# A change to a kernel

A Trainium2 kernel in raw Bass. Each change is traced through the code before it is run; then its result is given, and at the end why.

## The inputs

From the reference program:

~~~python
kernel_name = 'mk_cond_seq_d1_seqx_r2_dfc1d5'
~~~

The reference program's inputs, by name, type and shape:

~~~text
x: float32 [64, 128, 1024]
cond_2048: float32 [64, 1024]
L0_cond_W_ada: float32 [2048, 1024]
L0_cond_b_ada: float32 [2048]
L0_cond_Wq: float32 [1024, 1024]
L0_cond_Wkd: float32 [256, 1024]
L0_cond_Wku: float32 [256, 256]
L0_cond_Wvu: float32 [256, 256]
L0_cond_Wo: float32 [1024, 1024]
~~~

## The kernel

This version passes the check below. Parts that the changes do not touch are left out, as marked.

~~~python
from contextlib import ExitStack
import concourse.bass as bass
from concourse import mybir
ALU = mybir.AluOpType
ACT = mybir.ActivationFunctionType
AX = mybir.AxisListType
F32 = mybir.dt.float32
F32R = mybir.dt.float32r
P = 128
HEAD = 64
HALF = HEAD // 2
KV = 4
# ... lines 13 to 27 stand in the diff
            return ctx.enter_context(nc.sbuf_tensor(name, shape, dt))
        def bank(name):
# ... lines 30 to 78 stand in the diff
        out_stored = sem("out_stored")
# ... lines 80 to 86 stand in the diff
        ckv_done = sem("ckv_done")
        ckvt_done = sem("ckvt_done")
        q_done = sem("q_done")
        kv_done = sem("kv_done")
        kt_done = sem("kt_done")
        qt_done = sem("qt_done")
        s_done = sem("s_done")
        pt_done = sem("pt_done")
        pv_done = sem("pv_done")
        out_done = sem("out_done")
# ... lines 97 to 102 left out
        h_lower = sem("h_lower")
        h_upper = sem("h_upper")
        h_hi = sem("h_hi")
        ht_ready = sem("ht_ready")
        ckv_ready = sem("ckv_ready")
        ckvt_ready = sem("ckvt_ready")
        q_times_table = sem("q_times_table")
        q_ready = sem("q_ready")
        k_times_table = sem("k_times_table")
        k_ready = sem("k_ready")
        kt_ready = sem("kt_ready")
        qt_ready = sem("qt_ready")
        v_ready = sem("v_ready")
        max_ready = sem("max_ready")
        exp_done = sem("exp_done")
        inv_ready = sem("inv_ready")
        probs_ready = sem("probs_ready")
        pt_ready = sem("pt_ready")
# ... lines 121 to 136 stand in the diff
        block = ctx.enter_context(nc.Block())
        @block.sync
        def _(sp):
            def load_x(b):
                if again(b):
                    sp.wait_ge(xt_done, 2 * b)
                sp.dma_start(xs[:, :], x[bass.ds(b, 1), :, :].rearrange("a t c -> (a t) c")
                             ).then_inc(x_loaded, 16)
            def load_chunk(n):
                slot, turn = n % RING, n // RING
                if turn:
                    old = n - RING
                    if old < ADA:
                        sp.wait_ge(ada_done, old + 1)
                    else:
                        sp.wait_ge(lo_split, old - ADA + 1)
                sp.dma_start(ring[:, slot, :], chunk_src(n)).then_inc(chunk_loaded[slot], 16)
            def chunk_src(n):
                if n < KD0:
# ... lines 156 to 166 stand in the diff
                load_chunk(n)
# ... lines 168 to 183 stand in the diff
                    load_x(i + 3)
                for n in range(2):
                    sp.wait_ge(out_added, 2 * i + n + 1)
                    sp.dma_start(out[bass.ds(i, 1), :, n * N2:(n + 1) * N2].rearrange("a t c -> (a t) c"),
                                 res[:, n * N2:(n + 1) * N2]).then_inc(out_stored, 16)
            slot(0, True, True)
            with sp.Fori(1, B - 3) as i:
                slot(i, True, True)
            slot(B - 3, True, True, third=False)
            slot(B - 2, True, False)
            slot(B - 1, False, False)
            sp.wait_ge(out_stored, 32 * B)
        @block.tensor
        def _(pe):
# ... lines 198 to 221 stand in the diff
                        mm = pe.matmul(bank_ap, stationary(s, k), moving(m, k),
                                       start=(k == 0 and (s, m) == PASSES[0]),
                                       stop=(k == n_k - 1 and (s, m) == PASSES[-1]))
                return mm
            def ckv_product(b):
                pe.wait_ge(ht_ready, 2 * b + 2)
                if again(b):
                    pe.wait_ge(v_ready, b)
                split_product(Cb[:, 0:LATENT], lambda s, k: ht[:, s, k, :],
                              lambda m, k: wkd[:, m, k, :], range(KC), KC).then_inc(ckv_done, 1)
            def q_product(b, n, ks):
                if again(b) and 0 in ks:
                    pe.wait_ge(qt_ready, 2 * (b - 1) + n + 1)
                mm = split_product(Q_BANK[n][:, :], lambda s, k: ht[:, s, k, :],
                                   lambda m, k: wq[:, m, k, n * N2:(n + 1) * N2], ks, KC)
                if KC - 1 in ks:
                    mm.then_inc(q_done, 1)
            def ckv_transposes(b):
                pe.wait_ge(ckv_ready, b + 1)
                if again(b):
                    pe.wait_ge(kt_ready, b)
                for k in range(KL):
                    mm = pe.transpose(D[:, k * P:(k + 1) * P], ckv[:, k * P:(k + 1) * P], ident[:, :])
# ... lines 245 to 253 stand in the diff
                    mm = pe.transpose(D[:, p * P:(p + 1) * P], k_nat[:, p * P:(p + 1) * P], ident[:, :])
                mm.then_inc(kt_done, 1)
            def q_transposes(b, n):
                pe.wait_ge(q_ready, 2 * b + n + 1)
                for j in range(4):
                    c = 4 * n + j
# ... lines 260 to 362 stand in the diff
            slot(B - 2, True, False)
            slot(B - 1, False, False)
        @block.scalar
        def _(act):
# ... lines 367 to 441 stand in the diff
            slot(B - 2, True, False)
            slot(B - 1, False, False)
        @block.vector
        def _(dve):
            def row_stats(b):
                dve.wait_ge(x_loaded, 16 * (b + 1))
                for n in range(2):
                    dve.bn_stats(stats[:, n, :], xs[:, n * N2:(n + 1) * N2]).then_inc(half_stats, 1)
            def mean_and_variance(b):
                dve.bn_aggr(mean_var[:, :], stats[:, :, :].rearrange("p a s -> p (a s)")
                            ).then_inc(mean_done, 1)
                dve.wait_ge(mean_done, b + 1)
                dve.tensor_scalar(var_eps[:, :], mean_var[:, 1:2], LN_EPS, None, ALU.add
                                  ).then_inc(var_ready, 1)
            def normalise(b):
# ... lines 457 to 480 stand in the diff
                    dve.wait_ge(q_done, 2 * b)
                for half in range(2):
                    if half == 0:
                        dve.wait_ge(h_lower, b + 1)
                    else:
                        dve.wait_ge(h_upper, b + 1)
                    ks = slice(4 * half, 4 * half + 4)
                    dve.tensor_copy(ht[:, 0, ks, :], h_st[:, ks, :]).then_inc(h_hi, 1)
                for half in range(2):
                    ks = slice(4 * half, 4 * half + 4)
                    dve.wait_ge(h_hi, 2 * b + half + 1)
                    dve.tensor_tensor(ht[:, 1, ks, :], h_st[:, ks, :], ht[:, 0, ks, :].bitcast(F32),
# ... lines 493 to 537 stand in the diff
                dve.tensor_tensor(yt[:, 1, p, :, :], Y_BANK[p][:, :].rearrange("p (j t) -> p j t", t=P),
                                  yt[:, 0, p, :, :].bitcast(F32), ALU.subtract).then_inc(y_ready, 1)
            def add_residual(b, n):
                dve.wait_ge(out_done, 2 * b + n + 1)
                if n == 0:
                    dve.wait_ge(res_loaded, 16 * (b + 1))
                cols = slice(n * N2, (n + 1) * N2)
                dve.tensor_tensor(res[:, cols], Y_BANK[n][:, :], res[:, cols], ALU.add
                                  ).then_inc(out_added, 1)
            row_stats(0)
            dve.wait_ge(half_stats, 2)
# ... lines 549 to 558 stand in the diff
            row_stats(1)
            dve.wait_ge(half_stats, 4)
            mean_and_variance(1)
            for n in range(Q0, O0):
# ... lines 563 to 577 stand in the diff
                if nxt2:
                    row_stats(i + 2)
                    dve.wait_ge(half_stats, 2 * i + 6)
                if nxt:
# ... lines 582 to 604 stand in the diff
            slot(0, True, True)
            with dve.Fori(1, B - 2) as i:
                slot(i, True, True)
            slot(B - 2, True, False)
            slot(B - 1, False, False)
        @block.gpsimd
        def _(pool):
            def inverse_deviation(b):
# ... lines 613 to 632 stand in the diff
                               base=0, pattern=[[-1, P]], channel_multiplier=1).then_inc(ident_ready, 1)
# ... lines 634 to 639 stand in the diff
            add_q(0, 1)
            def slot(i, nxt, nxt2):
                if nxt2:
                    inverse_deviation(i + 2)
                normalise_probs(i, 0)
                normalise_probs(i, 1)
                if nxt:
                    add_q(i + 1, 0)
                    add_k(i + 1)
                normalise_probs(i, 2)
                normalise_probs(i, 3)
                if nxt:
                    add_q(i + 1, 1)
            slot(0, True, True)
            with pool.Fori(1, B - 2) as i:
                slot(i, True, True)
            slot(B - 2, True, False)
            slot(B - 1, False, False)
def rope_tables(tokens):
    import numpy as np
    freqs = (np.float32(1.0) / np.float32(10000.0) ** (np.arange(0, HEAD, 2, dtype=np.float32)
# ... lines 661 to 669 stand in the diff
    from concourse.bass_utils import run_bass_kernel_spmd
    x = np.ascontiguousarray(inputs["x"])
    rows, tokens, width = x.shape
    tiles = width // P
    def by_pairs(w):
        return w.reshape(KV // 2, 2, PER_KV, HEAD, -1).transpose(0, 2, 1, 3, 4).reshape(width, -1)
    w_q = by_pairs(np.asarray(inputs["L0_cond_Wq"])).T
    w_o = by_pairs(np.asarray(inputs["L0_cond_Wo"]).T)
    w_kd = np.asarray(inputs["L0_cond_Wkd"]).T
    w_kv = np.concatenate([np.asarray(inputs["L0_cond_Wku"]).T, np.asarray(inputs["L0_cond_Wvu"]).T], axis=1)
    w_ada = np.asarray(inputs["L0_cond_W_ada"])
    per = width // LATENT
# ... lines 682 to 692 stand in the diff
    arrays = {n: np.ascontiguousarray(a) for n, a in arrays.items()}
    nc = bacc.Bacc("TRN2", target_bir_lowering=False, num_devices=1)
    args = [nc.dram_tensor(n, a.shape, mybir.dt.from_np(a.dtype), kind="ExternalInput").ap()
            for n, a in arrays.items()]
    args.append(nc.dram_tensor("out_y", x.shape, F32, kind="ExternalOutput").ap())
    adaln_gqa_attention(nc, *args)
    return run_bass_kernel_spmd(nc, [arrays], core_ids=[0]).results[0]["out_y"]
~~~

## The check

Each version is built for the chip and then run in the instruction-level simulator with its race detector on. The run must end, and the outputs must be finite and agree with the reference within bounds. A version can fail by a data race, a semaphore race, a deadlock, NaN or inf, wrong values, a read of memory that it has not written, or a refusal by the build. The simulator fills memory that was never written with NaN and refuses most reads of bytes that still belong to an earlier tile.

## Change 1, to the kernel above

~~~diff
--- before.py
+++ after.py
@@ -13,15 +13,17 @@
 PER_KV = 4
 LATENT = 256
 LN_EPS = 1e-5
-RING = 6
+RING = 4
 PASSES = ((0, 0), (0, 1), (1, 0))
+PARTS = 2
 def adaln_gqa_attention(nc: bass.Bass, x, cond_t, w_ada, b_ada, w_q, w_kd, w_kv, w_o, rope, out):
     B, T, C = x.shape
     KC = C // P
     KL = LATENT // P
     N2 = C // 2
     ADA = 2 * KC
-    assert T == P and N2 == 512 and KV * PER_KV * HEAD == C
+    assert T == P and N2 == 512 and KV * PER_KV * HEAD == C and B == HEAD
+    mod_dram = nc.dram_tensor("modulation", [P, B, ADA], F32, kind="Internal").ap()
     ctx = ExitStack()
     with ctx:
         def sb(name, shape, dt=F32):
@@ -30,49 +32,51 @@
             return ctx.enter_context(nc.psum_tensor(name, [P, 512], F32))
         def sem(name):
             return ctx.enter_context(nc.semaphore(name))
-        wq = sb("wq", [P, 2, KC, C], F32R)
-        wo = sb("wo", [P, 2, KC, C], F32R)
-        wkd = sb("wkd", [P, 2, KC, LATENT], F32R)
-        wkv = sb("wkv", [P, KL, 2 * LATENT])
+        wq = sb("wq", [P, PARTS, KC, C], F32R)
+        wo = sb("wo", [P, PARTS, KC, C], F32R)
+        wkd = sb("wkd", [P, PARTS, KC, LATENT], F32R)
+        wkv = sb("wkv", [P, PARTS, KL, 2 * LATENT], F32R)
         ident = sb("ident", [P, P])
-        tables = sb("tables", [P, 4, HEAD])
-        scale1 = sb("scale1", [P, KC, B])
-        shift = sb("shift", [P, KC, B])
-        bias = sb("bias", [P, ADA])
+        tables = sb("tables", [P, 2, HEAD])
         minus_half = sb("minus_half", [P, 1])
         xs = sb("xs", [P, C])
         stats = sb("stats", [P, 2, 6])
         mean_var = sb("mean_var", [P, 2])
         var_eps = sb("var_eps", [P, 1])
         rstd = sb("rstd", [P, 1])
-        ht = sb("ht", [P, 2, KC, P], F32R)
+        mod = sb("mod", [P, ADA])
+        ht = sb("ht", [P, PARTS, KC, P], F32R)
         q_nat = sb("q_nat", [P, C])
         h_st = q_nat[:, :].rearrange("p (k t) -> p k t", t=P)
-        q_rot = sb("q_rot", [P, N2])
-        qt = sb("qt", [P, KC, P])
-        ckv = sb("ckv", [P, LATENT])
-        ckvt = sb("ckvt", [P, KL, P])
+        turned = sb("turned", [P, N2])
+        ckv = turned[:, 0:LATENT]
+        ckvt = sb("ckvt", [P, PARTS, KL, P], F32R)
         k_nat = sb("k_nat", [P, LATENT])
-        k_rot = sb("k_rot", [P, LATENT])
-        kt = sb("kt", [P, 2, P])
+        kt = sb("kt", [P, PARTS, 2, 2 * P], F32R)
         v = sb("v", [P, LATENT])
         neg_max = sb("neg_max", [P, KV * PER_KV])
         sums = sb("sums", [P, KV * PER_KV])
         inv_sums = sb("inv_sums", [P, KV * PER_KV])
-        ring_ctx = ExitStack()
-        ring = ring_ctx.enter_context(nc.sbuf_tensor("ring", [P, RING, C], F32))
-        ring_ctx.close()
-        probs = sb("probs", [P, KV, PER_KV, P])
+        with ExitStack() as early:
+            cond = early.enter_context(nc.sbuf_tensor("cond", [P, KC, B], F32))
+            ada_nat = early.enter_context(nc.sbuf_tensor("ada_nat", [P, 2, N2], F32))
+            bias = early.enter_context(nc.sbuf_tensor("bias", [P, ADA], F32))
+        qt = sb("qt", [P, PARTS, KC, P], F32R)
+        with ExitStack() as early:
+            mod_all = early.enter_context(nc.sbuf_tensor("mod_all", [P, B, ADA], F32))
+        probs = sb("probs", [P, PER_KV, 2, P])
+        with ExitStack() as early:
+            ring = early.enter_context(nc.sbuf_tensor("ring", [P, RING, C], F32))
         pt = sb("pt", [P, 2, PER_KV * P])
-        yt = sb("yt", [P, 2, 2, PER_KV, P], F32R)
+        yt = sb("yt", [P, PARTS, 2, PER_KV, P], F32R)
         res = sb("res", [P, C])
         A, Bk, Cb, D, E, F, G, H = (bank(f"bank_{n}") for n in "abcdefgh")
         Q_BANK = (A, Bk)
         S_BANK = (E, F)
         Y_BANK = (G, H)
-        cond = qt[:, :, 0:B]
         const_loaded = sem("const_loaded")
-        kvw_loaded = sem("kvw_loaded")
+        mod_stored = sem("mod_stored")
+        mod_loaded = sem("mod_loaded")
         chunk_loaded = [sem(f"chunk_loaded{n}") for n in range(RING)]
         x_loaded = sem("x_loaded")
         res_loaded = sem("res_loaded")
@@ -80,7 +84,14 @@
         ident_zero = sem("ident_zero")
         ident_ready = sem("ident_ready")
         ada_done = sem("ada_done")
-        ada_read = sem("ada_read")
+        ada_copied = sem("ada_copied")
+        ada_turned = sem("ada_turned")
+        mod_biased = sem("mod_biased")
+        mod_ready = sem("mod_ready")
+        kt_zeroed = sem("kt_zeroed")
+        ckvt_hi = sem("ckvt_hi")
+        kt_hi = sem("kt_hi")
+        qt_hi = sem("qt_hi")
         hi_split = sem("hi_split")
         lo_split = sem("lo_split")
         xt_done = sem("xt_done")
@@ -121,16 +132,21 @@
         y_hi = sem("y_hi")
         y_ready = sem("y_ready")
         out_added = sem("out_added")
-        N_KD, N_Q, N_O = KC * LATENT // C, KC, KC
-        KD0, Q0, O0 = ADA, ADA + N_KD, ADA + N_KD + N_Q
+        N_KD, N_Q, N_KVW, N_O = KC * LATENT // C, KC, 1, KC
+        KD0, Q0 = ADA, ADA + N_KD
+        KVW0 = Q0 + N_Q
+        O0 = KVW0 + N_KVW
         CHUNKS = O0 + N_O
+        SPLIT_ALL = CHUNKS - ADA
         def split_of(n):
             if n < Q0:
                 per = C // LATENT
                 k = (n - KD0) * per
                 return lambda part: wkd[:, part, k:k + per, :].rearrange("p k n -> p (k n)")
+            if n < KVW0:
+                return lambda part: wq[:, part, n - Q0, :]
             if n < O0:
-                return lambda part: wq[:, part, n - Q0, :]
+                return lambda part: wkv[:, part, :, :].rearrange("p k n -> p (k n)")
             return lambda part: wo[:, part, n - O0, :]
         def again(b):
             return not (isinstance(b, int) and b == 0)
@@ -156,11 +172,13 @@
                     return w_ada[n, :, :]
                 if n < Q0:
                     return w_kd[n - KD0, :, :]
+                if n < KVW0:
+                    return w_q[n - Q0, :, :]
                 if n < O0:
-                    return w_q[n - Q0, :, :]
+                    return w_kv
                 return w_o[n - O0, :, :]
             load_x(0)
-            sp.dma_start(cond, cond_t).then_inc(const_loaded, 16)
+            sp.dma_start(cond[:, :, :], cond_t).then_inc(const_loaded, 16)
             sp.dma_start(bias[:, :], b_ada).then_inc(const_loaded, 16)
             sp.dma_start(tables[:, :, :], rope).then_inc(const_loaded, 16)
             for n in range(KD0):
@@ -168,16 +186,24 @@
             load_x(1)
             for n in range(KD0, O0):
                 load_chunk(n)
-            sp.dma_start(wkv[:, :, :], w_kv).then_inc(kvw_loaded, 16)
+            sp.wait_ge(mod_ready, 2)
+            sp.dma_start(mod_dram, mod_all[:, :, :]).then_inc(mod_stored, 16)
             for n in range(O0, CHUNKS):
                 load_chunk(n)
             load_x(2)
+            sp.wait_ge(mod_stored, 16)
+            def load_mod(b):
+                sp.wait_ge(h_lower, b)
+                sp.wait_ge(h_upper, b)
+                sp.dma_start(mod[:, :], mod_dram[:, bass.ds(b, 1), :].rearrange("p a m -> p (a m)")
+                             ).then_inc(mod_loaded, 16)
             def slot(i, nxt, nxt2, third=True):
+                if nxt2:
+                    load_mod(i + 2)
                 if again(i):
                     sp.wait_ge(out_stored, 32 * i)
                 else:
-                    sp.wait_ge(lo_split, CHUNKS - ADA)
-                    sp.wait_ge(hi_split, CHUNKS - ADA)
+                    sp.wait_ge(lo_split, SPLIT_ALL)
                 sp.dma_start(res[:, :], x[bass.ds(i, 1), :, :].rearrange("a t c -> (a t) c")
                              ).then_inc(res_loaded, 16)
                 if nxt2 and third:
@@ -198,24 +224,25 @@
             def x_transposes(b):
                 pe.wait_ge(xn_ready, b + 1)
                 for half in range(2):
-                    if again(b):
-                        if half == 0:
-                            pe.wait_ge(h_lower, b)
-                        else:
-                            pe.wait_ge(h_upper, b)
                     for k in range(4):
                         c = 4 * half + k
                         mm = pe.transpose(S_BANK[half][:, k * P:(k + 1) * P], xs[:, c * P:(c + 1) * P],
                                           ident[:, :])
                     mm.then_inc(xt_done, 1)
-            def adaln(m):
-                pe.wait_ge(chunk_loaded[m % RING], 16 * (m // RING + 1))
-                if m >= 2:
-                    pe.wait_ge(ada_read, m - 1)
-                for k in range(KC):
-                    mm = pe.matmul(Y_BANK[m % 2][:, 0:B], ring[:, m % RING, k * P:(k + 1) * P],
-                                   cond[:, k, :], start=(k == 0), stop=(k == KC - 1))
+            def adaln(n):
+                pe.wait_ge(chunk_loaded[n % RING], 16 * (n // RING + 1))
+                k = n % KC
+                for half in range(2):
+                    mm = pe.matmul(Y_BANK[n // KC][half * B:(half + 1) * B, :], cond[:, k, :],
+                                   ring[:, n % RING, half * N2:(half + 1) * N2],
+                                   start=(k == 0), stop=(k == KC - 1))
                 mm.then_inc(ada_done, 1)
+            def ada_transposes(a):
+                pe.wait_ge(ada_copied, a + 1)
+                for j in range(4):
+                    mm = pe.transpose(Q_BANK[a][:, j * P:(j + 1) * P], ada_nat[:, a, j * P:(j + 1) * P],
+                                      ident[:, :])
+                mm.then_inc(ada_turned, 1)
             def split_product(bank_ap, stationary, moving, ks, n_k):
                 for k in ks:
                     for s, m in PASSES:
@@ -245,9 +272,8 @@
                 mm.then_inc(ckvt_done, 1)
             def kv_product(b):
                 pe.wait_ge(ckvt_ready, b + 1)
-                for k in range(KL):
-                    mm = pe.matmul(Cb[:, :], ckvt[:, k, :], wkv[:, k, :], start=(k == 0), stop=(k == KL - 1))
-                mm.then_inc(kv_done, 1)
+                split_product(Cb[:, :], lambda s, k: ckvt[:, s, k, :], lambda m, k: wkv[:, m, k, :],
+                              range(KL), KL).then_inc(kv_done, 1)
             def k_transposes(b):
                 pe.wait_ge(k_ready, b + 1)
                 for p in range(2):
@@ -260,103 +286,101 @@
                     mm = pe.transpose(Q_BANK[n][:, j * P:(j + 1) * P], q_nat[:, c * P:(c + 1) * P],
                                       ident[:, :])
                 mm.then_inc(qt_done, 1)
-            def scores(b, p, after_exp):
+            def scores(b, p):
                 pe.wait_ge(qt_ready, 2 * b + p + 1)
                 if p == 0:
                     pe.wait_ge(kt_ready, b + 1)
-                    pe.wait_ge(h_lower, after_exp)
-                    pe.wait_ge(h_upper, after_exp)
                 else:
-                    pe.wait_ge(exp_done, 4 * b + 2)
+                    pe.wait_ge(pt_ready, 4 * b + 2)
                 for j in range(PER_KV):
-                    for side in range(2):
-                        rows = slice(side * HEAD, (side + 1) * HEAD)
-                        mm = pe.matmul(S_BANK[side][:, j * P:(j + 1) * P], qt[rows, 4 * p + j, :],
-                                       kt[rows, p, :], start=True, stop=True)
-                        if j == PER_KV - 1:
-                            mm.then_inc(s_done, 1)
-            def p_transposes(b, g):
-                pe.wait_ge(probs_ready, 4 * b + g + 1)
-                if g < 2:
-                    pe.wait_ge(exp_done, 4 * b + 4)
-                else:
-                    pe.wait_ge(pt_ready, 4 * b + g - 1)
-                for j in range(PER_KV):
-                    mm = pe.transpose(S_BANK[g % 2][:, j * P:(j + 1) * P], probs[:, g, j, :], ident[:, :])
-                mm.then_inc(pt_done, 1)
-            def pv_product(b, g):
-                pe.wait_ge(pt_ready, 4 * b + g + 1)
-                if g == 0:
+                    for s, m in PASSES:
+                        mm = pe.matmul(S_BANK[j // 2][:, (j % 2) * 2 * P:(j % 2 + 1) * 2 * P],
+                                       qt[:, s, 4 * p + j, :], kt[:, m, p, :],
+                                       start=((s, m) == PASSES[0]), stop=((s, m) == PASSES[-1]))
+                    if j % 2:
+                        mm.then_inc(s_done, 1)
+            def p_transposes(b, p):
+                pe.wait_ge(probs_ready, 4 * b + 2 * p + 2)
+                for side in range(2):
+                    for j in range(PER_KV):
+                        mm = pe.transpose(S_BANK[side][:, j * P:(j + 1) * P], probs[:, j, side, :],
+                                          ident[:, :])
+                    mm.then_inc(pt_done, 1)
+            def pv_product(b, p):
+                if p == 0:
                     pe.wait_ge(v_ready, b + 1)
-                if again(b) and g % 2 == 0:
-                    pe.wait_ge(out_added, 2 * b - 1 + g // 2)
-                elif g == 0:
-                    pe.wait_ge(ada_read, ADA)
-                rows = slice(g % 2 * HEAD, (g % 2 + 1) * HEAD)
-                pe.matmul(Y_BANK[g // 2][rows, :], v[:, g * HEAD:(g + 1) * HEAD], pt[:, g % 2, :],
-                          start=True, stop=True).then_inc(pv_done, 1)
-            def out_product(b, n):
-                for p in range(2):
-                    if n == 0:
-                        pe.wait_ge(y_ready, 2 * b + p + 1)
-                    mm = split_product(Y_BANK[n][:, :], lambda s, c: yt[:, s, c // 4, c % 4, :],
-                                       lambda m, c: wo[:, m, c, n * N2:(n + 1) * N2],
-                                       range(4 * p, 4 * p + 4), KC)
-                mm.then_inc(out_done, 1)
-            def project(b):
-                ckv_product(b)
-                q_product(b, 0, range(0, 4))
-                ckv_transposes(b)
-                q_product(b, 0, range(4, 8))
-                kv_product(b)
+                if again(b):
+                    pe.wait_ge(out_added, 2 * b - 1 + p)
+                for side in range(2):
+                    pe.wait_ge(pt_ready, 4 * b + 2 * p + side + 1)
+                    g = 2 * p + side
+                    pe.matmul(Y_BANK[p][side * HEAD:(side + 1) * HEAD, :], v[:, g * HEAD:(g + 1) * HEAD],
+                              pt[:, side, :], start=True, stop=True).then_inc(pv_done, 1)
+            def out_product(b, n, ks):
+                if n == 0 and ks[0] % 4 == 0:
+                    pe.wait_ge(y_ready, 2 * b + ks[0] // 4 + 1)
+                mm = split_product(Y_BANK[n][:, :], lambda s, c: yt[:, s, c // 4, c % 4, :],
+                                   lambda m, c: wo[:, m, c, n * N2:(n + 1) * N2], ks, KC)
+                if KC - 1 in ks:
+                    mm.then_inc(out_done, 1)
             pe.wait_ge(ident_ready, 1)
             x_transposes(0)
             pe.wait_ge(const_loaded, 48)
-            for m in range(ADA):
-                adaln(m)
-            pe.wait_ge(hi_split, N_KD)
+            for n in range(ADA):
+                adaln(n)
+            for a in range(2):
+                ada_transposes(a)
             pe.wait_ge(lo_split, N_KD)
             ckv_product(0)
+            pe.wait_ge(mod_ready, 2)
             for k in range(KC):
-                pe.wait_ge(hi_split, N_KD + k + 1)
                 pe.wait_ge(lo_split, N_KD + k + 1)
                 q_product(0, 0, [k])
             ckv_transposes(0)
             q_product(0, 1, range(KC))
-            pe.wait_ge(kvw_loaded, 16)
+            pe.wait_ge(lo_split, N_KD + N_Q + N_KVW)
             kv_product(0)
             k_transposes(0)
             q_transposes(0, 0)
             q_transposes(0, 1)
+            pe.wait_ge(h_lower, 1)
+            pe.wait_ge(h_upper, 1)
             x_transposes(1)
-            scores(0, 0, 2)
-            pe.wait_ge(hi_split, CHUNKS - ADA)
-            pe.wait_ge(lo_split, CHUNKS - ADA)
+            pe.wait_ge(h_lower, 2)
+            pe.wait_ge(h_upper, 2)
+            scores(0, 0)
             def slot(i, nxt, nxt2):
                 if nxt:
-                    project(i + 1)
-                scores(i, 1, None)
+                    ckv_product(i + 1)
+                    q_product(i + 1, 0, range(0, 4))
+                    ckv_transposes(i + 1)
+                    q_product(i + 1, 0, range(4, 8))
+                p_transposes(i, 0)
+                if nxt:
+                    kv_product(i + 1)
+                scores(i, 1)
+                pv_product(i, 0)
                 if nxt:
                     q_product(i + 1, 1, range(KC))
                     k_transposes(i + 1)
-                p_transposes(i, 0)
+                    q_transposes(i + 1, 0)
                 p_transposes(i, 1)
-                if nxt:
-                    q_transposes(i + 1, 0)
-                pv_product(i, 0)
+                if not again(i):
+                    pe.wait_ge(lo_split, SPLIT_ALL)
+                out_product(i, 0, range(0, 2))
                 pv_product(i, 1)
-                p_transposes(i, 2)
-                p_transposes(i, 3)
+                out_product(i, 0, range(2, 4))
                 if nxt:
                     q_transposes(i + 1, 1)
-                pv_product(i, 2)
-                pv_product(i, 3)
                 if nxt2:
                     x_transposes(i + 2)
-                out_product(i, 0)
-                out_product(i, 1)
-                if nxt:
-                    scores(i + 1, 0, i + 3 if nxt2 else B)
+                out_product(i, 0, range(4, 8))
+                out_product(i, 1, range(KC))
+                if nxt2:
+                    pe.wait_ge(h_lower, i + 3)
+                    pe.wait_ge(h_upper, i + 3)
+                if nxt:
+                    scores(i + 1, 0)
             slot(0, True, True)
             with pe.Fori(1, B - 2) as i:
                 slot(i, True, True)
@@ -367,75 +391,85 @@
             def split_hi(n):
                 act.wait_ge(chunk_loaded[n % RING], 16 * (n // RING + 1))
                 act.activation(split_of(n)(0), ring[:, n % RING, :], ACT.Copy).then_inc(hi_split, 1)
-            def exps(b, g):
-                act.wait_ge(max_ready, 4 * b + g + 1)
-                if again(b):
-                    act.wait_ge(pt_done, 4 * (b - 1) + g + 1)
-                    act.wait_ge(inv_ready, 2 * (b - 1) + g // 2 + 1)
-                for j in range(PER_KV):
-                    n = PER_KV * g + j
-                    ex = act.activation(probs[:, g, j, :], S_BANK[g % 2][:, j * P:(j + 1) * P], ACT.Exp,
+            def exps(b, e):
+                act.wait_ge(max_ready, 4 * b + e + 1)
+                if again(b) or e >= 2:
+                    act.wait_ge(pt_done, 4 * b + 2 * (e // 2))
+                if again(b):
+                    act.wait_ge(inv_ready, 2 * (b - 1) + e // 2 + 1)
+                for r in range(4):
+                    n = 4 * e + r
+                    ex = act.activation(probs[:, 2 * (e % 2) + r // 2, r % 2, :],
+                                        S_BANK[e % 2][:, r * P:(r + 1) * P], ACT.Exp,
                                         bias=neg_max[:, n:n + 1], accum_out=sums[:, n:n + 1])
                 ex.then_inc(exp_done, 1)
-            def copy_kt(b):
+            def split_kt_hi(b):
                 act.wait_ge(kt_done, b + 1)
-                act.activation(kt[:, :, :], D[:, 0:2 * P], ACT.Copy).then_inc(kt_ready, 1)
-            def copy_qt(b, n):
+                for side in range(2):
+                    rows = slice(side * HEAD, (side + 1) * HEAD)
+                    hi = act.activation(kt[rows, 0, :, side * P:(side + 1) * P],
+                                        D[rows, 0:2 * P].rearrange("d (p s) -> d p s", s=P), ACT.Copy)
+                hi.then_inc(kt_hi, 1)
+            def split_qt_hi(b, n):
                 act.wait_ge(qt_done, 2 * b + n + 1)
-                act.activation(qt[:, 4 * n:4 * n + 4, :], Q_BANK[n][:, :], ACT.Copy).then_inc(qt_ready, 1)
+                act.activation(qt[:, 0, 4 * n:4 * n + 4, :], Q_BANK[n][:, :], ACT.Copy).then_inc(qt_hi, 1)
             def copy_v(b):
                 act.wait_ge(k_times_table, b + 1)
                 if again(b):
                     act.wait_ge(pv_done, 4 * b)
                 act.activation(v[:, :], Cb[:, LATENT:2 * LATENT], ACT.Copy).then_inc(v_ready, 1)
-            def copy_pt(b, g):
-                act.wait_ge(pt_done, 4 * b + g + 1)
-                if again(b) or g >= 2:
-                    act.wait_ge(pv_done, 4 * b + g - 1)
-                act.activation(pt[:, g % 2, :], S_BANK[g % 2][:, :], ACT.Copy).then_inc(pt_ready, 1)
+            def copy_pt(b, p, side):
+                act.wait_ge(pt_done, 4 * b + 2 * p + side + 1)
+                if again(b) or p:
+                    act.wait_ge(pv_done, 4 * b + 2 * p + side - 1)
+                act.activation(pt[:, side, :], S_BANK[side][:, :], ACT.Copy).then_inc(pt_ready, 1)
             def split_y_hi(b, p):
                 act.wait_ge(pv_done, 4 * b + 2 * p + 2)
                 if again(b):
                     act.wait_ge(out_done, 2 * b)
                 act.activation(yt[:, 0, p, :, :], Y_BANK[p][:, :], ACT.Copy).then_inc(y_hi, 1)
-            def modulate_lower(b):
+            def modulate_lower(b, scale, shift):
                 act.wait_ge(xt_done, 2 * b + 1)
                 for k in range(4):
                     h = act.activation(h_st[:, k, :], E[:, k * P:(k + 1) * P], ACT.Identity,
-                                       scale=scale1[:, k, bass.ds(b, 1)], bias=shift[:, k, bass.ds(b, 1)])
+                                       scale=scale(k), bias=shift(k))
                 h.then_inc(h_lower, 1)
-            act.wait_ge(ada_read, ADA)
-            modulate_lower(0)
+            act.wait_ge(mod_ready, 2)
+            modulate_lower(0, lambda k: mod_all[:, 0, k:k + 1], lambda k: mod_all[:, 0, KC + k:KC + k + 1])
             for n in range(KD0, O0):
                 split_hi(n)
-            copy_kt(0)
-            copy_qt(0, 0)
-            copy_qt(0, 1)
+            act.wait_ge(kt_zeroed, 1)
+            split_kt_hi(0)
+            split_qt_hi(0, 0)
+            split_qt_hi(0, 1)
             copy_v(0)
             act.wait_ge(ht_ready, 2)
-            modulate_lower(1)
-            for n in range(O0, CHUNKS):
-                split_hi(n)
-            act.wait_ge(lo_split, CHUNKS - ADA)
+            modulate_lower(1, lambda k: mod_all[:, 1, k:k + 1], lambda k: mod_all[:, 1, KC + k:KC + k + 1])
+            act.wait_ge(mod_stored, 16)
             def slot(i, nxt, nxt2):
-                for g in range(KV):
-                    exps(i, g)
-                if nxt:
-                    copy_kt(i + 1)
-                copy_pt(i, 0)
-                copy_pt(i, 1)
-                if nxt:
-                    copy_qt(i + 1, 0)
-                copy_pt(i, 2)
-                copy_pt(i, 3)
+                exps(i, 0)
+                exps(i, 1)
+                if not again(i):
+                    for n in range(O0, CHUNKS):
+                        split_hi(n)
+                    act.wait_ge(lo_split, SPLIT_ALL)
+                copy_pt(i, 0, 0)
+                copy_pt(i, 0, 1)
+                exps(i, 2)
+                exps(i, 3)
                 split_y_hi(i, 0)
                 if nxt:
-                    copy_qt(i + 1, 1)
+                    split_kt_hi(i + 1)
+                    split_qt_hi(i + 1, 0)
+                copy_pt(i, 1, 0)
+                copy_pt(i, 1, 1)
                 split_y_hi(i, 1)
                 if nxt:
+                    split_qt_hi(i + 1, 1)
                     copy_v(i + 1)
                 if nxt2:
-                    modulate_lower(i + 2)
+                    act.wait_ge(mod_loaded, 16 * (i + 1))
+                    modulate_lower(i + 2, lambda k: mod[:, k:k + 1], lambda k: mod[:, KC + k:KC + k + 1])
             slot(0, True, True)
             with act.Fori(1, B - 2) as i:
                 slot(i, True, True)
@@ -457,24 +491,29 @@
                 dve.wait_ge(rstd_ready, b + 1)
                 dve.tensor_scalar(xs[:, :], xs[:, :], mean_var[:, 0:1], rstd[:, 0:1],
                                   ALU.subtract, ALU.mult).then_inc(xn_ready, 1)
-            def adaln_bias(m):
-                dve.wait_ge(ada_done, m + 1)
-                if m < KC:
-                    dve.tensor_scalar(scale1[:, m, :], Y_BANK[m % 2][:, 0:B], bias[:, m:m + 1], 1.0,
-                                      ALU.add, ALU.add).then_inc(ada_read, 1)
-                else:
-                    dve.tensor_scalar(shift[:, m - KC, :], Y_BANK[m % 2][:, 0:B], bias[:, m:m + 1], None,
-                                      ALU.add).then_inc(ada_read, 1)
+            def copy_ada(a):
+                dve.wait_ge(ada_done, KC * (a + 1))
+                dve.tensor_copy(ada_nat[:, a, :], Y_BANK[a][:, :]).then_inc(ada_copied, 1)
+            def add_ada_bias(a):
+                dve.wait_ge(ada_turned, a + 1)
+                place = mod_all[:, :, a * KC:(a + 1) * KC].rearrange("p b (h j) -> p h j b", h=2)
+                dve.tensor_tensor(place, Q_BANK[a][:, :].rearrange("p (j h b) -> p h j b", h=2, b=B),
+                                  bias[:, a * KC:(a + 1) * KC].rearrange("p (h j o) -> p h j o", h=2, o=1)
+                                  .broadcast_to([P, 2, 4, B]), ALU.add
+                                  ).then_inc(mod_biased if a == 0 else mod_ready, 1)
+                if a == 0:
+                    dve.wait_ge(mod_biased, 1)
+                    dve.tensor_scalar(mod_all[:, :, 0:KC], mod_all[:, :, 0:KC], 1.0, None, ALU.add
+                                      ).then_inc(mod_ready, 1)
             def split_lo(n):
                 dve.wait_ge(hi_split, n - ADA + 1)
                 dve.tensor_tensor(split_of(n)(1), ring[:, n % RING, :], split_of(n)(0).bitcast(F32),
                                   ALU.subtract).then_inc(lo_split, 1)
-            def modulate_upper(b):
+            def modulate_upper(b, scale, shift):
                 dve.wait_ge(xt_done, 2 * b + 2)
                 for k in range(4, 8):
                     h = dve.tensor_scalar(h_st[:, k, :], F[:, (k - 4) * P:(k - 3) * P],
-                                          scale1[:, k, bass.ds(b, 1)], shift[:, k, bass.ds(b, 1)],
-                                          ALU.mult, ALU.add)
+                                          scale(k), shift(k), ALU.mult, ALU.add)
                 h.then_inc(h_upper, 1)
             def split_h(b):
                 if again(b):
@@ -493,45 +532,62 @@
                                       ALU.subtract).then_inc(ht_ready, 1)
             def copy_ckv(b):
                 dve.wait_ge(ckv_done, b + 1)
-                dve.tensor_copy(ckv[:, :], Cb[:, 0:LATENT]).then_inc(ckv_ready, 1)
-            def copy_ckvt(b):
+                if again(b):
+                    dve.wait_ge(q_ready, 2 * b)
+                dve.tensor_copy(ckv, Cb[:, 0:LATENT]).then_inc(ckv_ready, 1)
+            def split_ckvt(b):
                 dve.wait_ge(ckvt_done, b + 1)
-                dve.tensor_copy(ckvt[:, :, :], D[:, 0:LATENT].rearrange("p (k t) -> p k t", t=P)
-                                ).then_inc(ckvt_ready, 1)
+                src = D[:, 0:LATENT].rearrange("p (k t) -> p k t", t=P)
+                dve.tensor_copy(ckvt[:, 0, :, :], src).then_inc(ckvt_hi, 1)
+                dve.wait_ge(ckvt_hi, b + 1)
+                dve.tensor_tensor(ckvt[:, 1, :, :], src, ckvt[:, 0, :, :].bitcast(F32), ALU.subtract
+                                  ).then_inc(ckvt_ready, 1)
+            def split_kt_lo(b):
+                dve.wait_ge(kt_hi, b + 1)
+                for side in range(2):
+                    rows, cols = slice(side * HEAD, (side + 1) * HEAD), slice(side * P, (side + 1) * P)
+                    lo = dve.tensor_tensor(kt[rows, 1, :, cols],
+                                           D[rows, 0:2 * P].rearrange("d (p s) -> d p s", s=P),
+                                           kt[rows, 0, :, cols].bitcast(F32), ALU.subtract)
+                lo.then_inc(kt_ready, 1)
+            def split_qt_lo(b, n):
+                dve.wait_ge(qt_hi, 2 * b + n + 1)
+                cs = slice(4 * n, 4 * n + 4)
+                dve.tensor_tensor(qt[:, 1, cs, :], Q_BANK[n][:, :].rearrange("p (j t) -> p j t", t=P),
+                                  qt[:, 0, cs, :].bitcast(F32), ALU.subtract).then_inc(qt_ready, 1)
             def heads(ap):
                 return ap.rearrange("p (h d) -> p h d", d=HEAD)
-            def turn(src, straight, turned, table, signal):
+            def turn(src, straight, factor, signal):
                 n = heads(src).shape[1]
-                dve.tensor_tensor(heads(straight), heads(src),
-                                  tables[:, table:table + 1, :].broadcast_to([P, n, HEAD]), ALU.mult)
+                dve.scalar_tensor_tensor(heads(straight), heads(src), factor,
+                                         tables[:, 0:1, :].broadcast_to([P, n, HEAD]), ALU.mult, ALU.mult)
                 for a in range(2):
                     mine, other = slice(a * HALF, (a + 1) * HALF), slice((1 - a) * HALF, (2 - a) * HALF)
-                    last = dve.tensor_tensor(heads(turned)[:, :, mine], heads(src)[:, :, other],
-                                             tables[:, table + 1:table + 2, mine].broadcast_to([P, n, HALF]),
-                                             ALU.mult)
+                    last = dve.scalar_tensor_tensor(
+                        heads(turned[:, 0:n * HEAD])[:, :, mine], heads(src)[:, :, other], factor,
+                        tables[:, 1:2, mine].broadcast_to([P, n, HALF]), ALU.mult, ALU.mult)
                 last.then_inc(signal, 1)
             def turn_q(b, n):
                 dve.wait_ge(q_done, 2 * b + n + 1)
-                if again(b) or n:
-                    dve.wait_ge(q_ready, 2 * b + n)
-                turn(Q_BANK[n][:, :], q_nat[:, n * N2:(n + 1) * N2], q_rot[:, :], 0, q_times_table)
+                if n:
+                    dve.wait_ge(k_ready, b + 1)
+                turn(Q_BANK[n][:, :], q_nat[:, n * N2:(n + 1) * N2], 1.0, q_times_table)
             def turn_k(b):
                 dve.wait_ge(kv_done, b + 1)
-                if again(b):
-                    dve.wait_ge(kt_done, b)
-                turn(Cb[:, 0:LATENT], k_nat[:, :], k_rot[:, :], 2, k_times_table)
-            def maxima(b, g):
-                dve.wait_ge(s_done, 4 * b + g + 1)
-                if again(b):
-                    dve.wait_ge(exp_done, 4 * (b - 1) + g + 1)
-                dve.tensor_reduce(neg_max[:, PER_KV * g:PER_KV * (g + 1)],
-                                  S_BANK[g % 2][:, :].rearrange("p (j s) -> p j s", s=P),
+                dve.wait_ge(q_ready, 2 * b + 1)
+                turn(Cb[:, 0:LATENT], k_nat[:, :], HEAD ** -0.5, k_times_table)
+            def maxima(b, e):
+                dve.wait_ge(s_done, 4 * b + e + 1)
+                if again(b):
+                    dve.wait_ge(exp_done, 4 * (b - 1) + e + 1)
+                dve.tensor_reduce(neg_max[:, 4 * e:4 * e + 4],
+                                  S_BANK[e % 2][:, :].rearrange("p (r s) -> p r s", s=P),
                                   AX.X, ALU.max, negate=True).then_inc(max_ready, 1)
             def invert(b, p):
                 dve.wait_ge(exp_done, 4 * b + 2 * p + 2)
                 if again(b):
                     dve.wait_ge(probs_ready, 4 * (b - 1) + 2 * p + 2)
-                cols = slice(2 * p * PER_KV, 2 * (p + 1) * PER_KV)
+                cols = slice(8 * p, 8 * p + 8)
                 dve.reciprocal(inv_sums[:, cols], sums[:, cols]).then_inc(inv_ready, 1)
             def split_y_lo(b, p):
                 dve.wait_ge(y_hi, 2 * b + p + 1)
@@ -549,10 +605,12 @@
             mean_and_variance(0)
             normalise(0)
             dve.wait_ge(const_loaded, 48)
-            for m in range(ADA):
-                adaln_bias(m)
-            dve.wait_ge(ada_read, ADA)
-            modulate_upper(0)
+            copy_ada(0)
+            copy_ada(1)
+            add_ada_bias(0)
+            add_ada_bias(1)
+            dve.wait_ge(mod_ready, 2)
+            modulate_upper(0, lambda k: mod_all[:, 0, k:k + 1], lambda k: mod_all[:, 0, KC + k:KC + k + 1])
             split_h(0)
             for n in range(KD0, Q0):
                 split_lo(n)
@@ -563,15 +621,16 @@
                 split_lo(n)
             normalise(1)
             copy_ckv(0)
-            copy_ckvt(0)
+            split_ckvt(0)
             turn_q(0, 0)
             turn_k(0)
             turn_q(0, 1)
-            dve.wait_ge(qt_done, 2)
-            modulate_upper(1)
+            dve.wait_ge(kt_zeroed, 1)
+            split_kt_lo(0)
+            split_qt_lo(0, 0)
+            split_qt_lo(0, 1)
+            modulate_upper(1, lambda k: mod_all[:, 1, k:k + 1], lambda k: mod_all[:, 1, KC + k:KC + k + 1])
             split_h(1)
-            for n in range(O0, CHUNKS):
-                split_lo(n)
             def slot(i, nxt, nxt2):
                 maxima(i, 0)
                 maxima(i, 1)
@@ -582,23 +641,31 @@
                     copy_ckv(i + 1)
                 if nxt2:
                     mean_and_variance(i + 2)
-                if nxt:
-                    copy_ckvt(i + 1)
                 invert(i, 0)
+                if nxt:
+                    split_ckvt(i + 1)
                 if nxt2:
                     normalise(i + 2)
+                if not again(i):
+                    for n in range(O0, CHUNKS):
+                        split_lo(n)
                 if nxt:
                     turn_q(i + 1, 0)
                     turn_k(i + 1)
                 maxima(i, 2)
                 maxima(i, 3)
                 invert(i, 1)
+                split_y_lo(i, 0)
                 if nxt:
                     turn_q(i + 1, 1)
-                split_y_lo(i, 0)
+                    split_kt_lo(i + 1)
+                    split_qt_lo(i + 1, 0)
                 split_y_lo(i, 1)
-                if nxt2:
-                    modulate_upper(i + 2)
+                if nxt:
+                    split_qt_lo(i + 1, 1)
+                if nxt2:
+                    dve.wait_ge(mod_loaded, 16 * (i + 1))
+                    modulate_upper(i + 2, lambda k: mod[:, k:k + 1], lambda k: mod[:, KC + k:KC + k + 1])
                     split_h(i + 2)
                 add_residual(i, 0)
                 add_residual(i, 1)
@@ -613,20 +680,20 @@
                 pool.wait_ge(var_ready, b + 1)
                 pool.tensor_tensor(rstd[:, :], var_eps[:, :], minus_half[:, :], ALU.pow
                                    ).then_inc(rstd_ready, 1)
-            def normalise_probs(b, g):
-                if g % 2 == 0:
-                    pool.wait_ge(inv_ready, 2 * b + g // 2 + 1)
-                pool.tensor_tensor(probs[:, g, :, :], probs[:, g, :, :],
-                                   inv_sums[:, PER_KV * g:PER_KV * (g + 1)].rearrange("p (j o) -> p j o", o=1)
-                                   .broadcast_to([P, PER_KV, P]), ALU.mult).then_inc(probs_ready, 1)
+            def normalise_probs(b, e):
+                if e % 2 == 0:
+                    pool.wait_ge(inv_ready, 2 * b + e // 2 + 1)
+                tiles = probs[:, 2 * (e % 2):2 * (e % 2) + 2, :, :].rearrange("p j h s -> p (j h) s")
+                pool.tensor_tensor(tiles, tiles, inv_sums[:, 4 * e:4 * e + 4].rearrange("p (r o) -> p r o", o=1)
+                                   .broadcast_to([P, 4, P]), ALU.mult).then_inc(probs_ready, 1)
             def add_q(b, n):
                 pool.wait_ge(q_times_table, 2 * b + n + 1)
                 cols = slice(n * N2, (n + 1) * N2)
-                pool.tensor_tensor(q_nat[:, cols], q_nat[:, cols], q_rot[:, :], ALU.add
+                pool.tensor_tensor(q_nat[:, cols], q_nat[:, cols], turned[:, :], ALU.add
                                    ).then_inc(q_ready, 1)
             def add_k(b):
                 pool.wait_ge(k_times_table, b + 1)
-                pool.tensor_tensor(k_nat[:, :], k_nat[:, :], k_rot[:, :], ALU.add).then_inc(k_ready, 1)
+                pool.tensor_tensor(k_nat[:, :], k_nat[:, :], turned[:, 0:LATENT], ALU.add).then_inc(k_ready, 1)
             pool.memset(ident[:, :], 0.0).then_inc(ident_zero, 1)
             pool.wait_ge(ident_zero, 1)
             pool.affine_select(out=ident[:, :], in_=ident[:, :], compare_op=ALU.not_equal, fill=1.0,
@@ -634,6 +701,7 @@
             pool.memset(minus_half[:, :], -0.5).then_inc(half_set, 1)
             pool.wait_ge(half_set, 1)
             inverse_deviation(0)
+            pool.memset(kt[:, :, :, :].bitcast(F32), 0.0).then_inc(kt_zeroed, 1)
             inverse_deviation(1)
             add_q(0, 0)
             add_k(0)
@@ -661,9 +729,8 @@
                                                        / np.float32(HEAD))).astype(np.float32)
     emb = np.arange(tokens, dtype=np.float32)[:, None] * freqs[None, :]
     cos, sin = np.cos(emb), np.sin(emb)
-    cos = np.concatenate([cos, cos], axis=-1)
-    sin = np.concatenate([-sin, sin], axis=-1)
-    return np.ascontiguousarray(np.stack([cos, sin, cos / 8, sin / 8], axis=1), dtype=np.float32)
+    return np.ascontiguousarray(np.stack([np.concatenate([cos, cos], axis=-1),
+                                          np.concatenate([-sin, sin], axis=-1)], axis=1), dtype=np.float32)
 def kernel(**inputs):
     import numpy as np
     import concourse.bacc as bacc
@@ -682,11 +749,11 @@
     arrays = {
         "in_x": x,
         "in_cond_t": np.asarray(inputs["cond_2048"]).reshape(rows, tiles, P).transpose(2, 1, 0),
-        "in_w_ada": w_ada.reshape(2 * tiles, P, tiles, P).transpose(0, 3, 2, 1).reshape(2 * tiles, P, width),
+        "in_w_ada": w_ada.reshape(2, width, tiles, P).transpose(0, 2, 3, 1).reshape(2 * tiles, P, width),
         "in_b_ada": np.asarray(inputs["L0_cond_b_ada"]).reshape(2 * tiles, P).T,
         "in_w_q": w_q.reshape(tiles, P, width),
         "in_w_kd": w_kd.reshape(tiles // per, per, P, LATENT).transpose(0, 2, 1, 3).reshape(tiles // per, P, width),
-        "in_w_kv": w_kv.reshape(LATENT // P, P, 2 * LATENT).transpose(1, 0, 2),
+        "in_w_kv": w_kv.reshape(LATENT // P, P, 2 * LATENT).transpose(1, 0, 2).reshape(P, width),
         "in_w_o": w_o.reshape(tiles, P, width),
         "in_rope": rope_tables(tokens),
     }
~~~

### Trace

**Step 1. The diff, hunk by hunk.**
- Constants: RING goes 6→4, PARTS is new, B must be 64, and a DRAM scratch `mod_dram` [128, 64, 16] appears.
- Buffers: wkv, ckvt, kt, qt become hi/lo F32R pairs. `ckv` becomes an alias of `turned`. cond/ada_nat/bias lie under qt, mod_all under probs, ring under pt/yt/res.
- Semaphores: ada_read and kvw_loaded go; mod_*, ada_copied, ada_turned, kt_zeroed and *_hi come.
- Chunk numbering: wkv becomes one chunk between wq and wo.
- SP: the store of mod_all, `load_mod`, and a res wait on `SPLIT_ALL`.
- PE: adaln by chunk, ada_transposes, block-diagonal scores, a split kv_product, out_product in parts, and a new slot order.
- ACT: exps by e, kt/qt hi splits, and the wo splits moved into slot 0.
- DVE: ada copies and bias, lo splits, turn through `turned`, and the wo splits moved into slot 0 after `normalise(i + 2)`.
- Pool: the kt memset, and adds from `turned`.
- Host: layouts of w_ada, w_kv and rope.

**Step 2. Space.** In bytes per partition: wq and wo 131072, wkd 16384, wkv 8192 give 155648. ident and tables add 1024, minus_half 4, xs 4096, the statistics and mod 128, giving 160900. ht 8192, q_nat 4096, turned 2048, ckvt 2048, k_nat 1024, kt 4096, v 1024 and the three head vectors 192 give 183620. qt 8192 gives 191812, covering the early 6208. probs 4096 gives 195908, the same size as mod_all. ring needs 16384, and pt+yt+res is 4096+8192+4096 = 16384, so both end at 212292. The Trainium skill's SBUF page gives about 208 KiB usable, 212992. About 700 bytes remain, enough for small padding.

**Step 3. Aliases.** Does qt overwrite bias, cond or ada_nat too early? `split_qt_hi(0, 0)` follows `act.wait_ge(mod_ready, 2)`, which follows both bias adds and, through ada_turned, the transposes. Does probs overwrite mod_all? `exps(0, 0)` follows `act.wait_ge(mod_stored, 16)` and a max_ready that DVE raises after `split_h(1)`, which itself waits for both halves of h. Does pt or res overwrite ring? `act.wait_ge(lo_split, SPLIT_ALL)` and the SP wait stand in front.

**Step 4. adaLN layout.** Chunk n = 8a+k holds input tile k of half a. The output goes to `Y_BANK[n // KC]`, rows 0–63 and 64–127. The two `start` groups lie in different quadrants, which the skill's PSUM page calls independent. The transpose gives (j, h, b), channel tile 4h+j, matching `(h j)` in mod_all. The operands have three free dims, with one PSUM input.

**Step 5. Scores and probabilities.** Each j writes 256 columns, and groups in one bank run one after another, so a second `start` spoils no open sum. exps(b, 2) waits for pt_done 4b+2, so probs of p=0 have been transposed. scores(b, 1) waits for pt_ready 4b+2, so its banks are read out. normalise order r = (j, side) agrees with sums 4e+r. The off-diagonal zeros of kt come from Pool's memset, and ACT and DVE both wait for kt_zeroed.

**Step 6. `turned`.** copy_ckv(b) waits q_ready 2b. split_ckvt waits ckvt_done before turn_q(b, 0) writes. turn_k waits q_ready 2b+1. turn_q(b, 1) waits k_ready b+1. Pool adds in that same order, so no writer overtakes a reader.

**Step 7. Chunk loads against the moved splits.** With C = 1024: ADA = 16, KD0 = 16, Q0 = 18, KVW0 = 26, O0 = 27, CHUNKS = 35, SPLIT_ALL = 19. Does every ring refill find its slot released?

Chunk 16 waits `ada_done` 13. Chunks 20 to 26 wait lo_split 1 to 7, which DVE's prologue delivers: `range(KD0, Q0)` and `range(Q0, O0)` yield eleven splits, chunks 16 to 26. Chunks 27 to 30 wait lo_split 8 to 11, so they load as well.

Chunk 31: slot 3, turn 7, old = 27, `sp.wait_ge(lo_split, old - ADA + 1)` is lo_split ≥ 12. The twelfth split is `split_lo(27)`. The diff removes it from the DVE prologue and puts it in slot 0 under `if not again(i)`.

**Step 8. What stands in front of it on DVE.** In slot(0, True, True) DVE runs maxima(0, 0), maxima(0, 1), then, under nxt2, `row_stats(i + 2)`, which begins with `dve.wait_ge(x_loaded, 16 * (b + 1))` for b = 2, that is 48. Only load_x increments x_loaded, 16 at a time. load_x(0) and load_x(1) give 32.

load_x(2) stands on SP after `for n in range(O0, CHUNKS): load_chunk(n)`. SP issues its stream in order and is parked at chunk 31's wait. Could another route give lo_split 12? Only split_lo raises it, and only DVE runs split_lo. Could ACT help? It passes exps(0, 0) and exps(0, 1), then split_hi(27) to split_hi(30), raising hi_split to 15. It then stops at chunk 31's load. hi_split does not release SP.

So SP waits at lo_split ≥ 12 for DVE, and DVE waits at x_loaded ≥ 48 for SP. The cycle does not depend on timing. With the removed prologue loop `for n in range(O0, CHUNKS): split_lo(n)` the splits ran before any row_stats(2). Here they do not.

**Step 9. Is slot 0 reached?** `sp.wait_ge(mod_ready, 2)` is met by add_ada_bias. DVE's prologue needs hi_split 11 from ACT, which loads before chunk 27 satisfy, and kt_zeroed, which Pool sets after inverse_deviation(0). x_transposes(1) needs h_lower 1 and h_upper 1, both raised. Scores(0, 0) needs h 2, raised by the modulations of b = 1. Nothing printed stops the engines sooner.

**Step 10. Remaining places.** out_product waits y_ready 2b+1 at k=0 and 2b+2 at k=4. pv_product's out_added waits free Y banks 0 and 1. x_transposes(i+2) follows pv_product(i, 1), which has waited for pt_ready 4i+4. load_mod(b) waits for h_lower and h_upper b, so both readers of mod have finished.

**Step 11. Weighing.** Layouts, aliases and bank reuse close. The SP–DVE cycle of steps 7 and 8 holds on every schedule and comes in slot 0, before any output. An unseen build rule on the bitcast memset of kt, or a tight space sum, is only possible. The forecast is a hang: SP at chunk 31, DVE at row_stats(2), the other engines behind them.

Verdict before the run: it deadlocks (chance of passing: 3 in 100).

### Result

The version deadlocked.

~~~text
DeadlockException: Deadlock detected!
simulate(): machine quiescent with 19 timeline(s) still parked — deadlock:
  core 0 I-119: parked on SemWait { wait: SyncWait { sync_type: semaphore, id: 122, ant_name: Some("lo_split"), wait_mode: sem_ge_imm, wait_value: Some(12), wait_reg: None }, receive_overhead_ns: 0 }
  core 0 I-1253: parked on SemWait { wait: SyncWait { sync_type: semaphore, id: 106, ant_name: Some("chunk_loaded3"), wait_mode: sem_ge_imm, wait_value: Some(128), wait_reg: None }, receive_overhead_ns: 8 }
  core 0 I-1628: parked on SemWait { wait: SyncWait { sync_type: semaphore, id: 107, ant_name: Some("x_loaded"), wait_mode: sem_ge_imm, wait_value: Some(48), wait_reg: None }, receive_overhead_ns: 7 }
  core 0 I-1953: parked on SemWait { wait: SyncWait { sync_type: semaphore, id: 137, ant_name: Some("var_ready"), wait_mode: sem_ge_imm, wait_value: Some(3), wait_reg: None }, receive_overhead_ns: 35 }
[cut]
~~~

## Trying a fix

Steps 7 and 8 found this cycle: the message's lo_split 12 is SP at chunk 31, x_loaded 48 is DVE at row_stats(2), chunk_loaded3 128 is ACT, var_ready 3 is Pool. The message is cut. load_x(2) must precede the wo loads; the moved splits stay.

~~~diff
--- before.py
+++ after.py
@@ -189,7 +189,7 @@
             sp.wait_ge(mod_ready, 2)
             sp.dma_start(mod_dram, mod_all[:, :, :]).then_inc(mod_stored, 16)
+            load_x(2)
             for n in range(O0, CHUNKS):
                 load_chunk(n)
-            load_x(2)
             sp.wait_ge(mod_stored, 16)
             def load_mod(b):
~~~

load_x(2) waits for xt_done 4, which x_transposes(1) raises using only chunks up to 26. DVE then reaches split_lo(27), and chunks 31 to 34 follow. The counts and the space stay as they were. The new risk is SP holding chunks 27 to 30 until that transpose, which needs none of them. A fault in the later slots, hidden so far by the hang, weighs more. Chance of passing: 84 in 100.

The patched version passed the check.

The run confirms that the cycle is gone and that the later slots end with correct outputs; the patched version was not run on a chip. The patch cures the fault and keeps the moved splits. "load_x(2) must precede the wo loads" is too strong: it must only precede chunk 31, so it could stand between chunks 30 and 31.

## Why change 1 failed

The rule comes from the code: each engine's waits stand in its own stream, so whatever SP has queued behind a parked ring refill is held back with it.

The earlier kernel also loaded all the wo chunks before `load_x(2)`. DVE's prologue loop `for n in range(O0, CHUNKS): split_lo(n)`, which ran before any `row_stats(2)`, protected it. A chip would hang on the same waits (not run).

The trace in hindsight. The forecast was right. Steps 7 and 8 decided it, and the parked waits agree with them. The first result settles the doubts that step 11 kept open, the build's view of the kt memset and the tight space sum, since the program was built and ran as far as slot 0. The patched version then ran to the end and passed, so the deadlock hid no second fault that this check finds.

To carry over. When work that frees ring places moves later in one engine's stream, find the first refill that needs it, and check that nothing queued behind that refill is waited for ahead of the moved work.
